# Moving the residual and output-bias addition off VectorE: ScalarE shift, a plain store, then accumulating stores from GpSimd

A Trainium2 kernel in raw Bass, reviewed for correctness before it was run.

## The reference

~~~python
import numpy as np
import jax
import jax.numpy as jnp
def _softmax(x, axis=-1):
    return jax.nn.softmax(x, axis=axis)
def _gelu(x):
    return jax.nn.gelu(x, approximate=True)
def _silu(x):
    return jax.nn.silu(x)
def _sigmoid(x):
    return jax.nn.sigmoid(x)
def _layernorm(x, axis=-1, eps=1e-5):
    m = jnp.mean(x, axis=axis, keepdims=True)
    v = jnp.var(x, axis=axis, keepdims=True)
    return (x - m) / jnp.sqrt(v + eps)
def _scatter_add(tgt, idx, src, axis=0):
    return tgt.at[idx].add(src)
def _segment_sum(src, seg, n):
    return jax.ops.segment_sum(src, seg, n)
kernel_name = 'mk_conv_seq_d1_conv_nchw512_abba49'
def setup_inputs(seed: int = 0):
    np.random.seed(seed)
    _w = jnp.asarray
    def _rec_inputs():
        import jax
        import jax.numpy as jnp
        _gk = jax.random.key(seed)
        x = 7.22e-05 + 1 * jax.random.normal(jax.random.fold_in(_gk, 1), (16, 512, 32, 32), jnp.float32)
        return x
    x = _rec_inputs()
    def _L0_conv_setup():
        import jax, jax.numpy as jnp
        import numpy as np
        import math
        B, C, H, W = (16, 512, 32, 32)
        GROUPS = 32
        EPS = 1e-05
        def group_norm(x, w, b):
            Bx, Cx, Hx, Wx = x.shape
            xg = x.reshape(Bx, GROUPS, Cx // GROUPS, Hx, Wx)
            mean = xg.mean(axis=(2, 3, 4), keepdims=True)
            var = xg.var(axis=(2, 3, 4), keepdims=True)
            xg = (xg - mean) * jax.lax.rsqrt(var + EPS)
            xn = xg.reshape(Bx, Cx, Hx, Wx)
            return xn * w[None, :, None, None] + b[None, :, None, None]
        key = jax.random.key(seed)
        ks = jax.random.split(key, 4)
        x = jax.random.normal(ks[0], (B, C, H, W), dtype=jnp.float32)
        gn_w = jnp.ones((C,), dtype=jnp.float32)
        gn_b = jnp.zeros((C,), dtype=jnp.float32)
        qkv_w = jax.random.normal(ks[1], (3 * C, C), dtype=jnp.float32) * (1.0 / math.sqrt(C))
        qkv_b = jnp.zeros((3 * C,), dtype=jnp.float32)
        out_w = jax.random.normal(ks[2], (C, C), dtype=jnp.float32) * (1.0 / math.sqrt(C))
        out_b = jnp.zeros((C,), dtype=jnp.float32)
        return {'x': x, 'gn_w': gn_w, 'gn_b': gn_b, 'qkv_w': qkv_w, 'qkv_b': qkv_b, 'out_w': out_w, 'out_b': out_b}
    _L0_conv_all = _L0_conv_setup()
    _L0_conv_in = {k: v for k, v in _L0_conv_all.items() if k in ('gn_w', 'gn_b', 'qkv_w', 'qkv_b', 'out_w', 'out_b', )}
    del _L0_conv_all
    return {
        "x": x,
        "L0_conv_gn_w": _L0_conv_in["gn_w"],
        "L0_conv_gn_b": _L0_conv_in["gn_b"],
        "L0_conv_qkv_w": _L0_conv_in["qkv_w"],
        "L0_conv_qkv_b": _L0_conv_in["qkv_b"],
        "L0_conv_out_w": _L0_conv_in["out_w"],
        "L0_conv_out_b": _L0_conv_in["out_b"],
    }
def reference(x, L0_conv_gn_w, L0_conv_gn_b, L0_conv_qkv_w, L0_conv_qkv_b, L0_conv_out_w, L0_conv_out_b):
    import jax
    import jax.numpy as jnp
    def _L0_conv_ref(x, gn_w, gn_b, qkv_w, qkv_b, out_w, out_b):
        import jax, jax.numpy as jnp
        import numpy as np
        import math
        B, C, H, W = (16, 512, 32, 32)
        GROUPS = 32
        EPS = 1e-05
        def group_norm(x, w, b):
            Bx, Cx, Hx, Wx = x.shape
            xg = x.reshape(Bx, GROUPS, Cx // GROUPS, Hx, Wx)
            mean = xg.mean(axis=(2, 3, 4), keepdims=True)
            var = xg.var(axis=(2, 3, 4), keepdims=True)
            xg = (xg - mean) * jax.lax.rsqrt(var + EPS)
            xn = xg.reshape(Bx, Cx, Hx, Wx)
            return xn * w[None, :, None, None] + b[None, :, None, None]
        Bx, Cx, Hx, Wx = x.shape
        N = Hx * Wx
        h = group_norm(x, gn_w, gn_b)
        hf = h.reshape(Bx, Cx, N)
        qkv = jnp.einsum('oc,bcn->bon', qkv_w, hf) + qkv_b[None, :, None]
        q, k, v = jnp.split(qkv, 3, axis=1)
        q = q.transpose(0, 2, 1)
        v = v.transpose(0, 2, 1)
        scale = 1.0 / math.sqrt(Cx)
        attn = jnp.einsum('bnc,bcm->bnm', q, k) * scale
        attn = jax.nn.softmax(attn, axis=-1)
        o = jnp.einsum('bnm,bmc->bnc', attn, v)
        o = o.transpose(0, 2, 1)
        o = jnp.einsum('oc,bcn->bon', out_w, o) + out_b[None, :, None]
        return x + o.reshape(Bx, Cx, Hx, Wx)
    def _gn(v, G=32, eps=1e-5):
        B_, C_, H_, W_ = v.shape
        g = v.reshape(B_, G, C_ // G, H_, W_)
        m = jnp.mean(g, axis=(2, 3, 4), keepdims=True)
        s = jnp.var(g, axis=(2, 3, 4), keepdims=True)
        return ((g - m) / jnp.sqrt(s + eps)).reshape(v.shape)
    def _ln_c(v, eps=1e-6):
        m = jnp.mean(v, axis=1, keepdims=True)
        s = jnp.var(v, axis=1, keepdims=True)
        return (v - m) / jnp.sqrt(s + eps)
    def _ln_t(v, eps=1e-5):
        m = jnp.mean(v, axis=-1, keepdims=True)
        s = jnp.var(v, axis=-1, keepdims=True)
        return (v - m) / jnp.sqrt(s + eps)
    def _to_tokens(v):
        B_, C_, H_, W_ = v.shape
        return v.reshape(B_, C_, H_ * W_).transpose(0, 2, 1)
    def _from_tokens(t, like):
        B_, C_, H_, W_ = like.shape
        return t.transpose(0, 2, 1).reshape(B_, C_, H_, W_)
    x = _L0_conv_ref(x, L0_conv_gn_w, L0_conv_gn_b, L0_conv_qkv_w, L0_conv_qkv_b, L0_conv_out_w, L0_conv_out_b)
    return x
_drawn_inputs = setup_inputs
def setup_inputs(seed=0):
    import zlib
    import numpy as np
    out = dict(_drawn_inputs(seed))
    spreads = {'L0_conv_gn_w': (1.0, 0.6),
     'L0_conv_gn_b': (0.0, 0.1),
     'L0_conv_qkv_b': (0.0, 0.1),
     'L0_conv_out_b': (0.0, 0.1)}
    factors = {}
    for name, (base, spread) in spreads.items():
        noise = np.random.default_rng([zlib.crc32(name.encode()), seed]).standard_normal(out[name].shape)
        drawn = base * np.exp(spread * noise) if base else spread * noise
        out[name] = jnp.asarray(drawn.astype(out[name].dtype))
    for name, factor in factors.items():
        out[name] = (out[name] * factor).astype(out[name].dtype)
    return out
~~~

## The kernel before

This version passed the check below.

~~~python
from contextlib import ExitStack
import numpy as np
import concourse.bass as bass
from concourse import mybir
FP32 = mybir.dt.float32
FP32R = mybir.dt.float32r
ALU = mybir.AluOpType
ACT = mybir.ActivationFunctionType
AX = mybir.AxisListType
P = 128
B, C, H, W = 16, 512, 32, 32
N = H * W
GROUPS = 32
EPS = 1e-5
SCALE = 1.0 / float(C) ** 0.5
CT = C // P
MT = N // P
HALF = 512
NB = N // HALF
DMA = 16
T0, S0, S1, V0, A0, UNITS = 0, 8, 16, 24, 32, 40
RING = 7
BQ, BK, BV, GW, GB, BO = (CT * i for i in range(6))
def attention_kernel(nc, x, wq, wk, wv, wo_t, cols, block_avg, ident, out):
    x_v = x.rearrange("b (k p) n -> b p k n", p=P)
    out_v = out.rearrange("b (k p) n -> b p k n", p=P)
    w_v = [[w.rearrange("(k p) n -> p k n", p=P) for w in pair] for pair in ((wk, wq), (wv, wo_t))]
    ctx = ExitStack()
    with ctx:
        def sb(name, shape, dt=FP32):
            return ctx.enter_context(nc.sbuf_tensor(name, shape, dt))
        def sem(name):
            return ctx.enter_context(nc.semaphore(name))
        xs = sb("xs", [P, 2, CT, N])
        h_hi, h_lo = (sb(f"h_{s}", [P, CT, N], FP32R) for s in ("hi", "lo"))
        tv_hi, tv_lo = (sb(f"tv_{s}", [P, CT * N], FP32R) for s in ("hi", "lo"))
        p_hi, p_lo = (sb(f"p_{s}", [P, NB, MT, HALF], FP32R) for s in ("hi", "lo"))
        g_hi, g_lo = (sb(f"g_{s}", [P, CT, C], FP32R) for s in ("hi", "lo"))
        u_hi, u_lo = (sb(f"u_{s}", [P, CT, C], FP32R) for s in ("hi", "lo"))
        stage = sb("stage", [P, MT, HALF])
        run_max, all_max, run_sum, all_sum, inv = (
            sb(n, [P, HALF]) for n in ("run_max", "all_max", "run_sum", "all_sum", "inv"))
        col = sb("col", [P, 6 * CT])
        avg = sb("avg", [P, P])
        eye = sb("eye", [P, 1, P])
        ones = sb("ones", [P, 1])
        stats = sb("stats", [P, CT, NB, 6])
        mv = sb("mv", [P, CT, 2])
        gmean, dmean, spread, veps, rstd, h_scale, shift, h_bias, minus_half = (
            sb(n, [P, CT]) for n in ("gmean", "dmean", "spread", "veps", "rstd", "h_scale", "shift", "h_bias",
                                     "minus_half"))
        key_raw, keybias = sb("key_raw", [P, MT]), sb("keybias", [P, MT])
        t_bias, k_dir, out_bias = (sb(n, [P, CT]) for n in ("t_bias", "k_dir", "out_bias"))
        bb, bb_sum, bqk = sb("bb", [P, CT]), sb("bb_sum", [P, 1]), sb("bqk", [P, 1])
        ring = ctx.enter_context(nc.psum_tensor("ring", [P, RING, HALF], FP32))
        small = ctx.enter_context(nc.psum_tensor("small", [P, HALF], FP32))
        ps_mean, ps_var, ps_ob = (small[:, c:c + CT] for c in (16, 24, 48))
        ps_kd, ps_tb = (ring[:, 6, c:c + CT] for c in (32, 40))
        t_hi, t_lo = (t[:, :].rearrange("p (k n) -> p k n", k=CT) for t in (tv_hi, tv_lo))
        v_hi, v_lo = (t[:, :].rearrange("p (m c) -> p m c", m=MT) for t in (tv_hi, tv_lo))
        raw = [xs[:, 1, :, :].rearrange("p k n -> p (k n)").rearrange("p (k n) -> p k n", k=MT), stage]
        w_hi, w_lo = ([t[:, w, :, :] for w in range(2)] for t in (p_hi, p_lo))
        weighted = [run_max, all_max, run_sum]
        chunk = all_sum
        later_full = stage[:, :, :].rearrange("p m n -> p (m n)").rearrange("p (k n) -> p k n", k=CT)
        def h_full(b):
            return later_full if b else xs[:, 1, :, :]
        def bank(u):
            return ring[:, (u + 1) % RING, :]
        s_col = sem("cols_loaded")
        s_avg, s_eye = sem("avg_loaded"), sem("eye_loaded")
        s_w = [[sem(f"weights{w}_loaded{k}") for k in range(CT)] for w in range(2)]
        s_x = [sem(f"x_loaded{k}") for k in range(CT)]
        s_stored = [sem(f"stored{k}") for k in range(CT)]
        s_ones, s_half = sem("ones_set"), sem("minus_half_set")
        s_whi = [sem(f"weights{w}_hi_done") for w in range(2)]
        s_wlo = [sem(f"weights{w}_lo_done") for w in range(2)]
        s_weighted = [sem(f"rows_weighted{v}") for v in range(3)]
        s_chunk = [None] + [sem(f"chunk_weighted{v}") for v in (1, 2)]
        s_prod = [sem(f"product{w}_done") for w in range(2)]
        s_prod_hi = [sem(f"product{w}_hi_done") for w in range(2)]
        s_prod_lo = [sem(f"product{w}_lo_done") for w in range(2)]
        s_bb, s_bqk = sem("bias_dot_step"), sem("bias_dot_done")
        s_vec, s_vec_sb = sem("weight_vector_done"), sem("weight_vectors_copied")
        s_unit = sem("unit_done")
        s_stats, s_aggr = sem("stats_done"), sem("channel_stats_done")
        s_mean, s_var = sem("group_mean_done"), sem("group_var_done")
        s_norm, s_rstd = sem("norm_step"), sem("rstd_done")
        s_hf, s_hhi, s_hlo = sem("h_full_done"), sem("h_hi_done"), sem("h_lo_done")
        s_dot, s_dotall = sem("key_dot_step"), sem("key_dot_all")
        s_kstep, s_kb = sem("keybias_step"), sem("keybias_done")
        s_thi, s_tlo = sem("t_hi_done"), sem("t_lo_done")
        s_vhi, s_vlo = sem("v_hi_done"), sem("v_lo_done")
        s_copied = sem("scores_copied")
        s_rmax, s_allmax = sem("max_step"), sem("max_all")
        s_sub, s_exp = sem("max_subtracted"), sem("exp_done")
        s_phi, s_plo = sem("p_hi_done"), sem("p_lo_done")
        s_rsum = [sem(f"sum_step{nb}") for nb in range(NB)]
        s_allsum, s_inv = sem("sum_all"), sem("inverse_done")
        s_scaled, s_result = sem("output_scaled"), sem("result_done")
        s_carrier = sem("wait_carrier")
        NORM = 8
        def lone_wait(eng, which, count):
            eng.wait_ge(which, count)
            eng.sem_inc(s_carrier, 1)
        block = ctx.enter_context(nc.Block())
        @block.sync
        def _(sp):
            for k in range(CT):
                for side in range(2):
                    sp.dma_start(raw[0][:, 2 * k + side, :], w_v[0][side][:, k, :]).then_inc(s_w[0][k], DMA)
                if k == 0:
                    sp.dma_start(col[:, :], cols).then_inc(s_col, DMA)
            for k in range(CT):
                sp.dma_start(xs[:, 0, k, :], x_v[0, :, k, :]).then_inc(s_x[k], DMA)
            sp.dma_start(avg[:, :], block_avg).then_inc(s_avg, DMA)
            for k in range(CT):
                for side in range(2):
                    sp.dma_start(raw[1][:, 2 * k + side, :], w_v[1][side][:, k, :]).then_inc(s_w[1][k], DMA)
            sp.dma_start(eye[:, 0, :], ident).then_inc(s_eye, DMA)
            sp.wait_ge(s_kb, 1)
            for k in range(CT):
                sp.dma_start(xs[:, 1, k, :], x_v[1, :, k, :]).then_inc(s_x[k], DMA)
            for b in range(B):
                par = b % 2
                for nb in range(NB):
                    for c in range(CT):
                        here = slice(nb * HALF, (nb + 1) * HALF)
                        sp.wait_ge(s_result, b * 8 + nb * CT + c + 1)
                        sp.dma_start(out_v[b, :, c, here], xs[:, par, c, here]).then_inc(s_stored[c], DMA)
                if b + 2 < B:
                    for k in range(CT):
                        sp.wait_ge(s_stored[k], (b + 1) * NB * DMA)
                        sp.dma_start(xs[:, par, k, :], x_v[b + 2, :, k, :]).then_inc(s_x[k], DMA)
            for k in range(CT):
                sp.wait_ge(s_stored[k], B * NB * DMA)
        @block.tensor
        def _(pe):
            def three(ps_out, st_hi, st_lo, m_hi, m_lo, first, last):
                nc.tensor.matmul(ps_out, st_hi, m_hi, start=first, stop=False)
                nc.tensor.matmul(ps_out, st_hi, m_lo, start=False, stop=False)
                return nc.tensor.matmul(ps_out, st_lo, m_hi, start=False, stop=last)
            def bank_free(u):
                b, j = divmod(u - RING, UNITS)
                if b < 0:
                    if u - RING < -CT:
                        pe.wait_ge(s_prod_lo[0], u + 2)
                    else:
                        pe.wait_ge(s_prod_lo[1], u - RING + CT + 1)
                elif j < S0:
                    pe.wait_ge(s_tlo, b * 8 + j + 1)
                elif j < V0:
                    pe.wait_ge(s_copied, b * 16 + j - S0 + 1)
                elif j < A0:
                    pe.wait_ge(s_vlo, b * 8 + j - V0 + 1)
                else:
                    pe.wait_ge(s_result, b * 8 + j - A0 + 1)
            def weight_vector(v, dst):
                pe.wait_ge(s_weighted[v], CT)
                for i in range(CT):
                    a = nc.tensor.matmul(dst[:, i:i + 1], weighted[v][:, i * P:(i + 1) * P], ones[:, :],
                                         start=True, stop=True)
                a.then_inc(s_vec, 1)
            def group_mean(n):
                pe.wait_ge(s_aggr, n * CT + CT)
                nc.tensor.matmul(ps_mean, avg[:, :], mv[:, :, 0], start=True, stop=True).then_inc(s_mean, 1)
            def group_var(n):
                pe.wait_ge(s_norm, n * NORM + 4)
                nc.tensor.matmul(ps_var, avg[:, :], spread[:, :], start=True, stop=True).then_inc(s_var, 1)
            for k in range(CT):
                pe.wait_ge(s_wlo[0], k + 1)
                for i in range(CT):
                    cs = slice(i * P, (i + 1) * P)
                    a = three(ring[:, i, :], w_hi[0][:, 2 * k, cs], w_lo[0][:, 2 * k, cs],
                              w_hi[0][:, 2 * k + 1, :], w_lo[0][:, 2 * k + 1, :], k == 0, k == CT - 1)
                    if k == CT - 1:
                        a.then_inc(s_prod[0], 1)
            pe.wait_ge(s_avg, DMA)
            group_mean(0)
            pe.wait_ge(s_ones, 1)
            weight_vector(0, ps_kd)
            weight_vector(1, ps_tb)
            group_var(0)
            pe.wait_ge(s_wlo[1], CT)
            for i in range(CT):
                cs = slice(i * P, (i + 1) * P)
                if i == 2:
                    pe.wait_ge(s_vec_sb, 2)
                if i == CT - 1:
                    pe.wait_ge(s_prod_lo[0], 1)
                for k in range(CT):
                    a = three(bank(i - CT), w_hi[1][:, 2 * k, cs], w_lo[1][:, 2 * k, cs],
                              w_hi[1][:, 2 * k + 1, :], w_lo[1][:, 2 * k + 1, :], k == 0, k == CT - 1)
                a.then_inc(s_prod[1], 1)
            def t_units(b):
                for j in range(NB * CT):
                    half, i = j // CT, j % CT
                    u = b * UNITS + T0 + j
                    here, cs = slice(half * HALF, (half + 1) * HALF), slice(i * P, (i + 1) * P)
                    bank_free(u)
                    if b == 0 and j == 0:
                        pe.wait_ge(s_prod_lo[0], CT)
                    for k in range(CT):
                        if j == 0:
                            pe.wait_ge(s_hlo, b * CT + k + 1)
                        a = three(bank(u), g_hi[:, k, cs], g_lo[:, k, cs], h_hi[:, k, here], h_lo[:, k, here],
                                  k == 0, k == CT - 1)
                    a.then_inc(s_unit, 1)
            def score_units(b, nb):
                here = slice(nb * HALF, (nb + 1) * HALF)
                for m in range(MT):
                    u = b * UNITS + (S0, S1)[nb] + m
                    ms = slice(m * P, (m + 1) * P)
                    bank_free(u)
                    if nb == 0 and m in (0, CT):
                        pe.wait_ge(s_tlo, b * 8 + m + CT)
                    if nb == 1 and b + 1 < B and m == 4:
                        group_mean(b + 1)
                    for k in range(CT):
                        a = three(bank(u), t_hi[:, k, ms], t_lo[:, k, ms], h_hi[:, k, here], h_lo[:, k, here],
                                  k == 0, k == CT - 1)
                    a.then_inc(s_unit, 1)
            def v_units(b):
                for m in range(MT):
                    u = b * UNITS + V0 + m
                    ms = slice(m * P, (m + 1) * P)
                    bank_free(u)
                    if b == 0 and m == 0:
                        pe.wait_ge(s_prod_lo[1], CT)
                    if b + 1 < B and m == 3:
                        group_var(b + 1)
                    for k in range(CT):
                        a = three(bank(u), h_hi[:, k, ms], h_lo[:, k, ms], u_hi[:, k, :], u_lo[:, k, :],
                                  k == 0, k == CT - 1)
                    a.then_inc(s_unit, 1)
            def output_units(b, nb):
                for c in range(CT):
                    u = b * UNITS + A0 + nb * CT + c
                    cs = slice(c * P, (c + 1) * P)
                    bank_free(u)
                    for m in range(MT):
                        if c == 0:
                            if nb == 0:
                                pe.wait_ge(s_vlo, b * 8 + m + 1)
                            pe.wait_ge(s_plo, b * 16 + nb * MT + m + 1)
                        a = three(bank(u), v_hi[:, m, cs], v_lo[:, m, cs], p_hi[:, nb, m, :], p_lo[:, nb, m, :],
                                  m == 0, m == MT - 1)
                    a.then_inc(s_unit, 1)
            for b in range(B):
                t_units(b)
                if b == 0:
                    weight_vector(2, ps_ob)
                score_units(b, 0)
                score_units(b, 1)
                v_units(b)
                output_units(b, 0)
                output_units(b, 1)
        @block.scalar
        def _(act):
            def weight_part(w, k):
                act.wait_ge(s_w[w][k], 2 * DMA)
                nc.scalar.activation(w_hi[w][:, 2 * k:2 * k + 2, :], raw[w][:, 2 * k:2 * k + 2, :],
                                     ACT.Copy).then_inc(s_whi[w], 1)
            def product_part(w, i, dst, src):
                act.wait_ge(s_prod[w], i + 1)
                nc.scalar.activation(dst[:, i, :], src, ACT.Identity).then_inc(s_prod_hi[w], 1)
            def h_part(n, k):
                nc.scalar.activation(h_hi[:, k, :], xs[:, n % 2, k, :], ACT.Identity, bias=h_bias[:, k:k + 1],
                                     scale=h_scale[:, k:k + 1]).then_inc(s_hhi, 1)
            def full_part(n, k):
                nc.scalar.activation(h_full(n)[:, k, :], xs[:, n % 2, k, :], ACT.Identity, bias=h_bias[:, k:k + 1],
                                     scale=h_scale[:, k:k + 1]).then_inc(s_hf, 1)
            for k in range(CT):
                weight_part(0, k)
            for k in range(CT):
                weight_part(1, k)
            for i in range(CT):
                product_part(0, i, g_hi, ring[:, i, :])
            act.wait_ge(s_norm, NORM)
            for k in range(CT):
                if k == 0:
                    act.wait_ge(s_wlo[0], CT)
                    act.wait_ge(s_weighted[0], CT)
                    act.wait_ge(s_weighted[1], CT)
                full_part(0, k)
                h_part(0, k)
            for i in range(CT):
                product_part(1, i, u_hi, bank(i - CT))
            act.wait_ge(s_vec_sb, 2)
            def copy_scores(b, nb, m):
                u = b * UNITS + (S0, S1)[nb] + m
                act.wait_ge(s_unit, u + 1)
                if nb == 1:
                    act.wait_ge(s_plo, b * 16 + max(m, 1) + 1)
                elif m == 0:
                    act.wait_ge(s_kb, b + 1)
                    if b == 0:
                        act.wait_ge(s_weighted[2], CT)
                nc.scalar.activation(stage[:, m, :], bank(u), ACT.Identity,
                                     bias=keybias[:, m:m + 1]).then_inc(s_copied, 1)
            def exponential(b, nb, m):
                act.wait_ge(s_sub, b * 16 + nb * MT + m + 1)
                nc.scalar.activation(stage[:, m, :], stage[:, m, :], ACT.Exp, scale=SCALE).then_inc(s_exp, 1)
            def p_part(b, nb, m):
                act.wait_ge(s_exp, b * 16 + nb * MT + m + 1)
                nc.scalar.activation(p_hi[:, nb, m, :], stage[:, m, :], ACT.Copy).then_inc(s_phi, 1)
            def v_part(b, m):
                u = b * UNITS + V0 + m
                act.wait_ge(s_unit, u + 1)
                nc.scalar.activation(v_hi[:, m, :], bank(u), ACT.Identity).then_inc(s_vhi, 1)
            for b in range(B):
                for j in range(NB * CT):
                    half, i = j // CT, j % CT
                    u = b * UNITS + T0 + j
                    act.wait_ge(s_unit, u + 1)
                    nc.scalar.activation(t_hi[:, i, half * HALF:(half + 1) * HALF], bank(u), ACT.Identity,
                                         bias=t_bias[:, i:i + 1]).then_inc(s_thi, 1)
                for m in range(MT):
                    copy_scores(b, 0, m)
                for m in range(MT):
                    exponential(b, 0, m)
                    p_part(b, 0, m)
                    if m >= 2:
                        copy_scores(b, 1, m - 2)
                copy_scores(b, 1, MT - 2)
                copy_scores(b, 1, MT - 1)
                v_part(b, 0)
                v_part(b, 1)
                for m in range(MT):
                    exponential(b, 1, m)
                    if m + 2 < MT:
                        v_part(b, m + 2)
                    p_part(b, 1, m)
                if b + 1 < B:
                    act.wait_ge(s_norm, (b + 1) * NORM + NORM)
                    for k in range(CT):
                        h_part(b + 1, k)
                    act.wait_ge(s_rsum[1], (b + 1) * 3)
                    act.wait_ge(s_plo, (b + 1) * 16)
                    for k in range(CT):
                        full_part(b + 1, k)
        @block.gpsimd
        def _(pool):
            nc.gpsimd.memset(minus_half[:, :], -0.5).then_inc(s_half, 1)
            pool.wait_ge(s_half, 1)
            pool.wait_ge(s_bb, 2)
            nc.gpsimd.partition_all_reduce(bqk[:, :], bb_sum[:, :], P, bass.bass_isa.ReduceOp.add).then_inc(s_bqk, 1)
            def weighted_rows(v, w, side, bias, k):
                pool.wait_ge(s_w[w][k], 2 * DMA)
                rows, by = raw[w][:, 2 * k + side, :], col[:, bias + k:bias + k + 1].to_broadcast([P, C])
                if k == 0:
                    nc.gpsimd.tensor_tensor(weighted[v][:, :], rows, by, ALU.mult).then_inc(s_weighted[v], 1)
                else:
                    pool.wait_ge(s_weighted[v], k)
                    nc.gpsimd.tensor_tensor(chunk[:, :], rows, by, ALU.mult).then_inc(s_chunk[v], 1)
                    pool.wait_ge(s_chunk[v], k)
                    nc.gpsimd.tensor_tensor(weighted[v][:, :], weighted[v][:, :], chunk[:, :],
                                            ALU.add).then_inc(s_weighted[v], 1)
            def inverse_deviation(n):
                pool.wait_ge(s_norm, n * NORM + 5)
                nc.gpsimd.tensor_tensor(rstd[:, :], veps[:, :], minus_half[:, :], ALU.pow).then_inc(s_rstd, 1)
            pool.wait_ge(s_col, DMA)
            for k in range(CT):
                weighted_rows(1, 0, 1, BK, k)
            inverse_deviation(0)
            for k in range(CT):
                weighted_rows(2, 1, 1, BV, k)
            def key_dot_all(b):
                lone_wait(pool, s_dot, (b + 1) * CT)
                nc.gpsimd.partition_all_reduce(h_full(b)[:, 1, :], h_full(b)[:, 0, :], P,
                                               bass.bass_isa.ReduceOp.add).then_inc(s_dotall, 1)
            def max_all(b, nb):
                lone_wait(pool, s_rmax, b * 14 + (nb + 1) * 7)
                nc.gpsimd.partition_all_reduce(all_max[:, :], run_max[:, :], P,
                                               bass.bass_isa.ReduceOp.max).then_inc(s_allmax, 1)
            def sum_all(b, nb):
                lone_wait(pool, s_rsum[nb], (b + 1) * (7, 3)[nb])
                nc.gpsimd.partition_all_reduce(all_sum[:, :], run_sum[:, :], P,
                                               bass.bass_isa.ReduceOp.add).then_inc(s_allsum, 1)
            key_dot_all(0)
            for b in range(B):
                max_all(b, 0)
                max_all(b, 1)
                sum_all(b, 0)
                if b + 1 < B:
                    inverse_deviation(b + 1)
                pool.wait_ge(s_inv, b * 2 + 1)
                sum_all(b, 1)
                if b + 1 < B:
                    key_dot_all(b + 1)
        @block.vector
        def _(dve):
            nc.vector.memset(ones[:, :], 1.0).then_inc(s_ones, 1)
            dve.wait_ge(s_col, DMA)
            nc.vector.tensor_tensor(bb[:, :], col[:, BQ:BQ + CT], col[:, BK:BK + CT], ALU.mult).then_inc(s_bb, 1)
            dve.wait_ge(s_bb, 1)
            nc.vector.tensor_reduce(bb_sum[:, :], bb[:, :], AX.X, ALU.add).then_inc(s_bb, 1)
            def weight_rest(w, k):
                dve.wait_ge(s_whi[w], k + 1)
                here = slice(2 * k, 2 * k + 2)
                nc.vector.tensor_tensor(w_lo[w][:, here, :], raw[w][:, here, :], w_hi[w][:, here, :].bitcast(FP32),
                                        ALU.subtract).then_inc(s_wlo[w], 1)
            def weighted_rows(k):
                rows, by = raw[0][:, 2 * k, :], col[:, BQ + k:BQ + k + 1]
                if k == 0:
                    a = nc.vector.tensor_scalar(weighted[0][:, :], rows, by, None, ALU.mult)
                else:
                    dve.wait_ge(s_weighted[0], k)
                    a = nc.vector.scalar_tensor_tensor(weighted[0][:, :], rows, by, weighted[0][:, :], ALU.mult,
                                                       ALU.add)
                a.then_inc(s_weighted[0], 1)
            def product_rest(w, i, dst_lo, dst_hi, src):
                dve.wait_ge(s_prod_hi[w], i + 1)
                nc.vector.tensor_tensor(dst_lo[:, i, :], src, dst_hi[:, i, :].bitcast(FP32),
                                        ALU.subtract).then_inc(s_prod_lo[w], 1)
            def stats_part(n, q):
                k, half = q // NB, q % NB
                if half == 0:
                    dve.wait_ge(s_x[k], (n + 1) * DMA)
                nc.vector.bn_stats(stats[:, k, half, :],
                                   xs[:, n % 2, k, half * HALF:(half + 1) * HALF]).then_inc(s_stats, 1)
            def stats_close(n):
                lone_wait(dve, s_stats, (n + 1) * (CT * NB))
                for k in range(CT):
                    nc.vector.bn_aggr(mv[:, k, :], stats[:, k, :, :].rearrange("p s e -> p (s e)")).then_inc(s_aggr, 1)
            def about_mean(n):
                at = n * NORM
                dve.wait_ge(s_mean, n + 1)
                nc.vector.tensor_copy(gmean[:, :], ps_mean).then_inc(s_norm, 1)
                nc.vector.tensor_tensor(dmean[:, :], ps_mean, mv[:, :, 0], ALU.subtract).then_inc(s_norm, 1)
                dve.wait_ge(s_norm, at + 2)
                nc.vector.tensor_tensor(shift[:, :], dmean[:, :], dmean[:, :], ALU.mult).then_inc(s_norm, 1)
                dve.wait_ge(s_norm, at + 3)
                nc.vector.tensor_tensor(spread[:, :], shift[:, :], mv[:, :, 1], ALU.add).then_inc(s_norm, 1)
            def variance(n):
                dve.wait_ge(s_var, n + 1)
                nc.vector.tensor_scalar(veps[:, :], ps_var, EPS, None, ALU.add).then_inc(s_norm, 1)
            def affine(n):
                dve.wait_ge(s_rstd, n + 1)
                nc.vector.tensor_tensor(h_scale[:, :], rstd[:, :], col[:, GW:GW + CT], ALU.mult).then_inc(s_norm, 1)
                dve.wait_ge(s_norm, n * NORM + 6)
                nc.vector.tensor_tensor(shift[:, :], h_scale[:, :], gmean[:, :], ALU.mult).then_inc(s_norm, 1)
                dve.wait_ge(s_norm, n * NORM + 7)
                nc.vector.tensor_tensor(h_bias[:, :], col[:, GB:GB + CT], shift[:, :], ALU.subtract).then_inc(s_norm, 1)
            def h_rest(n, k):
                dve.wait_ge(s_hf, n * CT + k + 1)
                dve.wait_ge(s_hhi, n * CT + k + 1)
                nc.vector.tensor_tensor(h_lo[:, k, :], h_full(n)[:, k, :], h_hi[:, k, :].bitcast(FP32),
                                        ALU.subtract).then_inc(s_hlo, 1)
            def key_dot(n, k):
                acc = h_full(n)[:, 0, :]
                if k == 0:
                    a = nc.vector.tensor_scalar(acc, acc, k_dir[:, 0:1], None, ALU.mult)
                else:
                    dve.wait_ge(s_dot, n * CT + k)
                    a = nc.vector.scalar_tensor_tensor(acc, h_full(n)[:, k, :], k_dir[:, k:k + 1], acc, ALU.mult,
                                                       ALU.add)
                a.then_inc(s_dot, 1)
            def key_bias(n):
                own = h_full(n)[:, 2, :].rearrange("p (m q) -> p m q", m=MT)
                dve.wait_ge(s_dotall, n + 1)
                nc.vector.tensor_tensor(own, h_full(n)[:, 1, :].rearrange("p (m q) -> p m q", m=MT),
                                        eye[:, :, :].to_broadcast([P, MT, P]), ALU.mult).then_inc(s_kstep, 1)
                dve.wait_ge(s_kstep, n * 2 + 1)
                nc.vector.tensor_reduce(key_raw[:, :], own, AX.X, ALU.add).then_inc(s_kstep, 1)
                dve.wait_ge(s_kstep, n * 2 + 2)
                nc.vector.tensor_scalar(keybias[:, :], key_raw[:, :], bqk[:, :], None, ALU.add).then_inc(s_kb, 1)
            for k in range(CT):
                weight_rest(0, k)
                weighted_rows(k)
            for q in range(CT * NB):
                stats_part(0, q)
            stats_close(0)
            weight_rest(1, 0)
            about_mean(0)
            weight_rest(1, 1)
            variance(0)
            weight_rest(1, 2)
            affine(0)
            weight_rest(1, 3)
            dve.wait_ge(s_vec, 2)
            nc.vector.tensor_copy(k_dir[:, :], ps_kd).then_inc(s_vec_sb, 1)
            nc.vector.tensor_copy(t_bias[:, :], ps_tb).then_inc(s_vec_sb, 1)
            for i in range(CT):
                product_rest(0, i, g_lo, g_hi, ring[:, i, :])
            for k in range(CT):
                h_rest(0, k)
            dve.wait_ge(s_vec_sb, 2)
            for i in range(CT):
                product_rest(1, i, u_lo, u_hi, bank(i - CT))
                key_dot(0, i)
            dve.wait_ge(s_eye, DMA)
            dve.wait_ge(s_bqk, 1)
            def t_rest(b, j):
                half, i = j // CT, j % CT
                here = slice(half * HALF, (half + 1) * HALF)
                dve.wait_ge(s_thi, b * 8 + j + 1)
                nc.vector.scalar_tensor_tensor(t_lo[:, i, here], bank(b * UNITS + T0 + j), t_bias[:, i:i + 1],
                                               t_hi[:, i, here].bitcast(FP32), ALU.add,
                                               ALU.subtract).then_inc(s_tlo, 1)
            def v_rest(b, m):
                dve.wait_ge(s_vhi, b * 8 + m + 1)
                nc.vector.tensor_tensor(v_lo[:, m, :], bank(b * UNITS + V0 + m), v_hi[:, m, :].bitcast(FP32),
                                        ALU.subtract).then_inc(s_vlo, 1)
            def max_step(b, nb, m):
                dve.wait_ge(s_copied, b * 16 + nb * MT + m + 1)
                so_far = stage[:, 0, :]
                if m > 1:
                    dve.wait_ge(s_rmax, b * 14 + nb * 7 + m - 1)
                    so_far = run_max[:, :]
                nc.vector.tensor_tensor(run_max[:, :], so_far, stage[:, m, :], ALU.max).then_inc(s_rmax, 1)
            def subtract_max(b, nb, m):
                if m == 0:
                    dve.wait_ge(s_allmax, b * 2 + nb + 1)
                nc.vector.tensor_tensor(stage[:, m, :], stage[:, m, :], all_max[:, :], ALU.subtract).then_inc(s_sub, 1)
            def sum_step(b, m):
                dve.wait_ge(s_exp, b * 16 + m + 1)
                so_far = stage[:, 0, :]
                if m > 1:
                    dve.wait_ge(s_rsum[0], b * 7 + m - 1)
                    so_far = run_sum[:, :]
                nc.vector.tensor_tensor(run_sum[:, :], so_far, stage[:, m, :], ALU.add).then_inc(s_rsum[0], 1)
            def sum_tree(b):
                dve.wait_ge(s_plo, (b + 1) * 16)
                nc.vector.tensor_tensor(stage[:, 0:4, :], stage[:, 0:4, :], stage[:, 4:8, :],
                                        ALU.add).then_inc(s_rsum[1], 1)
                dve.wait_ge(s_rsum[1], b * 3 + 1)
                nc.vector.tensor_tensor(stage[:, 0:2, :], stage[:, 0:2, :], stage[:, 2:4, :],
                                        ALU.add).then_inc(s_rsum[1], 1)
                dve.wait_ge(s_rsum[1], b * 3 + 2)
                dve.wait_ge(s_allsum, b * 2 + 1)
                nc.vector.tensor_tensor(run_sum[:, :], stage[:, 0, :], stage[:, 1, :], ALU.add).then_inc(s_rsum[1], 1)
            def p_rest(b, nb, m):
                dve.wait_ge(s_phi, b * 16 + nb * MT + m + 1)
                nc.vector.tensor_tensor(p_lo[:, nb, m, :], stage[:, m, :], p_hi[:, nb, m, :].bitcast(FP32),
                                        ALU.subtract).then_inc(s_plo, 1)
            def inverse(b, nb):
                dve.wait_ge(s_allsum, b * 2 + nb + 1)
                nc.vector.reciprocal(inv[:, :], all_sum[:, :]).then_inc(s_inv, 1)
            def scale_output(b, nb, c):
                at = bank(b * UNITS + A0 + nb * CT + c)
                dve.wait_ge(s_inv, b * 2 + nb + 1)
                dve.wait_ge(s_unit, b * UNITS + A0 + nb * CT + c + 1)
                nc.vector.tensor_tensor(at, at, inv[:, :], ALU.mult).then_inc(s_scaled, 1)
            def add_input(b, nb, c):
                at = bank(b * UNITS + A0 + nb * CT + c)
                dve.wait_ge(s_scaled, b * 8 + CT * nb + c + 1)
                here = xs[:, b % 2, c, nb * HALF:(nb + 1) * HALF]
                nc.vector.scalar_tensor_tensor(here, at, out_bias[:, c:c + 1], here, ALU.add,
                                               ALU.add).then_inc(s_result, 1)
            for b in range(B):
                more = b + 1 < B
                for j in range(NB * CT):
                    if b > 0 and j == 0:
                        scale_output(b - 1, 1, 3)
                        add_input(b - 1, 1, 3)
                    t_rest(b, j)
                    if j == 1:
                        key_bias(b)
                if b == 0:
                    dve.wait_ge(s_vec, 3)
                    nc.vector.tensor_tensor(out_bias[:, :], ps_ob, col[:, BO:BO + CT], ALU.add).then_inc(s_vec_sb, 1)
                for m in range(1, MT):
                    max_step(b, 0, m)
                    if more and m < MT - 1:
                        stats_part(b + 1, m - 1)
                if more:
                    stats_part(b + 1, 6)
                    stats_part(b + 1, 7)
                    stats_close(b + 1)
                for m in range(MT):
                    subtract_max(b, 0, m)
                    if m >= 2:
                        sum_step(b, m - 1)
                    if m >= 1:
                        p_rest(b, 0, m - 1)
                    if m >= 4:
                        max_step(b, 1, m - 3)
                    if more and m == 5:
                        about_mean(b + 1)
                sum_step(b, MT - 1)
                p_rest(b, 0, MT - 1)
                for m in range(MT - 3, MT):
                    max_step(b, 1, m)
                v_rest(b, 0)
                v_rest(b, 1)
                for m in range(MT):
                    subtract_max(b, 1, m)
                    if m >= 1:
                        p_rest(b, 1, m - 1)
                    if m + 2 < MT:
                        v_rest(b, m + 2)
                    if more and m == 2:
                        variance(b + 1)
                    if more and m == 6:
                        affine(b + 1)
                p_rest(b, 1, MT - 1)
                inverse(b, 0)
                sum_tree(b)
                if b == 0:
                    dve.wait_ge(s_vec_sb, 3)
                for c in range(CT):
                    scale_output(b, 0, c)
                    if more:
                        h_rest(b + 1, c)
                    add_input(b, 0, c)
                    if more and c >= 1:
                        key_dot(b + 1, c - 1)
                if more:
                    key_dot(b + 1, 3)
                inverse(b, 1)
                for c in range(CT if not more else CT - 1):
                    scale_output(b, 1, c)
                    add_input(b, 1, c)
def kernel(x, L0_conv_gn_w, L0_conv_gn_b, L0_conv_qkv_w, L0_conv_qkv_b, L0_conv_out_w, L0_conv_out_b):
    import concourse.bacc as bacc
    from concourse.bass_utils import run_bass_kernel_spmd
    rows = np.concatenate([np.asarray(a).reshape(-1, P) for a in
                           (L0_conv_qkv_b, L0_conv_gn_w, L0_conv_gn_b, L0_conv_out_b)])
    arrays = {
        "x_in": np.ascontiguousarray(x).reshape(B, C, N),
        "wq": np.ascontiguousarray(L0_conv_qkv_w[0:C]),
        "wk": np.ascontiguousarray(L0_conv_qkv_w[C:2 * C]),
        "wv": np.ascontiguousarray(L0_conv_qkv_w[2 * C:3 * C]),
        "wo_t": np.ascontiguousarray(np.asarray(L0_conv_out_w).T),
        "cols": np.ascontiguousarray(rows.T),
        "block_avg": np.kron(np.eye(P * GROUPS // C), np.full((C // GROUPS,) * 2, GROUPS / C)).astype(np.float32),
        "ident": np.eye(P, dtype=np.float32),
    }
    nc = bacc.Bacc("TRN2", target_bir_lowering=False, num_devices=1, dynamic_dma_scratch_size=1024)
    ins = [nc.dram_tensor(n, a.shape, mybir.dt.from_np(a.dtype), kind="ExternalInput").ap() for n, a in arrays.items()]
    out = nc.dram_tensor("out", (B, C, N), FP32, kind="ExternalOutput").ap()
    attention_kernel(nc, *ins, out)
    r = run_bass_kernel_spmd(nc, [arrays], core_ids=[0])
    return r.results[0]["out"].reshape(B, C, H, W)
~~~

## The change

The residual and output bias no longer cost VectorE a second pass per output unit. ScalarE adds `out_bias` to the input tile in place and SyncE stores that to `out`. VectorE then writes the normalised attention output over the same tile, and GpSimd adds it to `out` with an accumulating DMA. This halves VectorE's work in the output phase and frees each PSUM bank after one instruction.

~~~diff
--- before.py
+++ after.py
@@ -96,9 +96,11 @@
         s_sub, s_exp = sem("max_subtracted"), sem("exp_done")
         s_phi, s_plo = sem("p_hi_done"), sem("p_lo_done")
         s_rsum = [sem(f"sum_step{nb}") for nb in range(NB)]
         s_allsum, s_inv = sem("sum_all"), sem("inverse_done")
-        s_scaled, s_result = sem("output_scaled"), sem("result_done")
+        s_shifted = sem("input_shifted")
+        s_sent = [sem(f"shifted_input_stored{k}") for k in range(CT)]
+        s_result = sem("result_done")
         s_carrier = sem("wait_carrier")
         NORM = 8
         def lone_wait(eng, which, count):
             eng.wait_ge(which, count)
@@ -122,13 +124,11 @@
             for k in range(CT):
                 sp.dma_start(xs[:, 1, k, :], x_v[1, :, k, :]).then_inc(s_x[k], DMA)
             for b in range(B):
                 par = b % 2
-                for nb in range(NB):
-                    for c in range(CT):
-                        here = slice(nb * HALF, (nb + 1) * HALF)
-                        sp.wait_ge(s_result, b * 8 + nb * CT + c + 1)
-                        sp.dma_start(out_v[b, :, c, here], xs[:, par, c, here]).then_inc(s_stored[c], DMA)
+                for k in range(CT):
+                    sp.wait_ge(s_shifted, b * CT + k + 1)
+                    sp.dma_start(out_v[b, :, k, :], xs[:, par, k, :]).then_inc(s_sent[k], DMA)
                 if b + 2 < B:
                     for k in range(CT):
                         sp.wait_ge(s_stored[k], (b + 1) * NB * DMA)
                         sp.dma_start(xs[:, par, k, :], x_v[b + 2, :, k, :]).then_inc(s_x[k], DMA)
@@ -307,8 +307,13 @@
             def v_part(b, m):
                 u = b * UNITS + V0 + m
                 act.wait_ge(s_unit, u + 1)
                 nc.scalar.activation(v_hi[:, m, :], bank(u), ACT.Identity).then_inc(s_vhi, 1)
+            def shift_input(b, k):
+                if b == 0 and k == 0:
+                    act.wait_ge(s_vec_sb, 3)
+                here = xs[:, b % 2, k, :]
+                nc.scalar.activation(here, here, ACT.Identity, bias=out_bias[:, k:k + 1]).then_inc(s_shifted, 1)
             for b in range(B):
                 for j in range(NB * CT):
                     half, i = j // CT, j % CT
                     u = b * UNITS + T0 + j
@@ -316,8 +321,10 @@
                     nc.scalar.activation(t_hi[:, i, half * HALF:(half + 1) * HALF], bank(u), ACT.Identity,
                                          bias=t_bias[:, i:i + 1]).then_inc(s_thi, 1)
                 for m in range(MT):
                     copy_scores(b, 0, m)
+                    if m < CT:
+                        shift_input(b, m)
                 for m in range(MT):
                     exponential(b, 0, m)
                     p_part(b, 0, m)
                     if m >= 2:
@@ -376,8 +383,15 @@
             def sum_all(b, nb):
                 lone_wait(pool, s_rsum[nb], (b + 1) * (7, 3)[nb])
                 nc.gpsimd.partition_all_reduce(all_sum[:, :], run_sum[:, :], P,
                                                bass.bass_isa.ReduceOp.add).then_inc(s_allsum, 1)
+            def add_output(b, nb, c):
+                here = slice(nb * HALF, (nb + 1) * HALF)
+                if nb == 0:
+                    pool.wait_ge(s_sent[c], (b + 1) * DMA)
+                pool.wait_ge(s_result, b * 8 + nb * CT + c + 1)
+                nc.gpsimd.dma_start(out_v[b, :, c, here], xs[:, b % 2, c, here],
+                                    accum_op=ALU.add).then_inc(s_stored[c], DMA)
             key_dot_all(0)
             for b in range(B):
                 max_all(b, 0)
                 max_all(b, 1)
@@ -385,10 +399,14 @@
                 if b + 1 < B:
                     inverse_deviation(b + 1)
                 pool.wait_ge(s_inv, b * 2 + 1)
                 sum_all(b, 1)
+                for c in range(CT):
+                    add_output(b, 0, c)
                 if b + 1 < B:
                     key_dot_all(b + 1)
+                for c in range(CT):
+                    add_output(b, 1, c)
         @block.vector
         def _(dve):
             nc.vector.memset(ones[:, :], 1.0).then_inc(s_ones, 1)
             dve.wait_ge(s_col, DMA)
@@ -537,24 +555,19 @@
             def inverse(b, nb):
                 dve.wait_ge(s_allsum, b * 2 + nb + 1)
                 nc.vector.reciprocal(inv[:, :], all_sum[:, :]).then_inc(s_inv, 1)
             def scale_output(b, nb, c):
-                at = bank(b * UNITS + A0 + nb * CT + c)
                 dve.wait_ge(s_inv, b * 2 + nb + 1)
+                if nb == 0:
+                    dve.wait_ge(s_sent[c], (b + 1) * DMA)
                 dve.wait_ge(s_unit, b * UNITS + A0 + nb * CT + c + 1)
-                nc.vector.tensor_tensor(at, at, inv[:, :], ALU.mult).then_inc(s_scaled, 1)
-            def add_input(b, nb, c):
-                at = bank(b * UNITS + A0 + nb * CT + c)
-                dve.wait_ge(s_scaled, b * 8 + CT * nb + c + 1)
-                here = xs[:, b % 2, c, nb * HALF:(nb + 1) * HALF]
-                nc.vector.scalar_tensor_tensor(here, at, out_bias[:, c:c + 1], here, ALU.add,
-                                               ALU.add).then_inc(s_result, 1)
+                nc.vector.tensor_tensor(xs[:, b % 2, c, nb * HALF:(nb + 1) * HALF],
+                                        bank(b * UNITS + A0 + nb * CT + c), inv[:, :], ALU.mult).then_inc(s_result, 1)
             for b in range(B):
                 more = b + 1 < B
                 for j in range(NB * CT):
                     if b > 0 and j == 0:
                         scale_output(b - 1, 1, 3)
-                        add_input(b - 1, 1, 3)
                     t_rest(b, j)
                     if j == 1:
                         key_bias(b)
                 if b == 0:
@@ -596,23 +609,19 @@
                         affine(b + 1)
                 p_rest(b, 1, MT - 1)
                 inverse(b, 0)
                 sum_tree(b)
-                if b == 0:
-                    dve.wait_ge(s_vec_sb, 3)
                 for c in range(CT):
                     scale_output(b, 0, c)
                     if more:
                         h_rest(b + 1, c)
-                    add_input(b, 0, c)
                     if more and c >= 1:
                         key_dot(b + 1, c - 1)
                 if more:
                     key_dot(b + 1, 3)
                 inverse(b, 1)
                 for c in range(CT if not more else CT - 1):
                     scale_output(b, 1, c)
-                    add_input(b, 1, c)
 def kernel(x, L0_conv_gn_w, L0_conv_gn_b, L0_conv_qkv_w, L0_conv_qkv_b, L0_conv_out_w, L0_conv_out_b):
     import concourse.bacc as bacc
     from concourse.bass_utils import run_bass_kernel_spmd
     rows = np.concatenate([np.asarray(a).reshape(-1, P) for a in
~~~

## The check

The check is the build for the chip, then a run in the instruction-level simulator with its race detector on. The run must end, and the outputs must be finite and agree with the reference within bounds. The ways it can end:

A. it passes
B. a data race: two accesses to the same memory (SBUF, PSUM or DRAM) that nothing orders, a PSUM bank conflict among them
C. a semaphore race: a wait that different increments can meet, or an increment or clear that is not ordered with a wait and can change what the wait sees
D. deadlock or hang: instructions wait on each other for ever, whether the build finds the cycle, the simulator stops, or the run times out
E. NaN or inf turns up in an output or on the way
F. wrong values: finite, but they differ from the reference by more than the check allows
G. a read of memory that was never written or still holds another tile's data, or an access out of bounds
H. the build refuses the kernel: no space, an operand or instruction that the hardware rules do not allow, or a check of the builder such as low-precision accumulation
I. the chip stops the program with an error

## The review, before the run

**`xs[:, par, k, :]`, the reused tile.** Its order per batch is load, statistics and `h_part`/`full_part` reads, shift in place, SP store, VectorE overwrite, GpSimd DMA, reload.
- Shift after reads: `shift_input(b, 0)` follows `copy_scores(b, 0, 0)`, which waits `s_kb >= b + 1`. That count follows `s_dotall`, `s_dot`, and the `s_hf`/`s_hhi` waits in `h_rest`. The raw input is therefore no longer needed.
- Store after shift: `sp.wait_ge(s_shifted, b * CT + k + 1)`, with four in-order ACT increments per batch.
- Overwrite after store: `dve.wait_ge(s_sent[c], (b + 1) * DMA)` for `nb == 0`. The second half follows in VectorE order, and the store covered both halves.
- DMA after overwrite: `pool.wait_ge(s_result, b * 8 + nb * CT + c + 1)`.
- Reload after DMA: `s_stored[k] >= (b + 1) * NB * DMA`, which is 32 per batch from two accumulating DMAs.

**`out` in DRAM.** The Trainium skill, "DMA: Bandwidth & Descriptors", says an accumulate reads its destination and later writes it with nothing holding the bytes between. Here the plain store is complete first, because GpSimd waits `s_sent[c]` before the `nb == 0` add and the `nb == 1` add follows it. The halves are disjoint and each byte receives one add. The same page limits accumulate to GpSimd, which is the issuer.

**Counts that could mix batches.** For b <= 13, SP issues the stores of b+1 only after its `s_stored` waits for b. GpSimd's adds for b+1 wait on those stores, so they cannot fill batch b's count. After b = 14 there is no such wait, but the last wait is the total, 16·2·16 = 512. For `s_sent` at b = 14, the b = 15 store needs `s_shifted`. That follows `s_kb` 16 and `key_dot_all(15)`, which GpSimd runs after its `s_sent` waits of batch 14.

**Deadlock.** GpSimd runs `sum_all(b,1)`, the first four adds, `key_dot_all(b+1)`, then the last four. The first adds need `scale_output(b,0,c)`, whose neighbours on VectorE wait only on ACT and on VectorE's own earlier instructions. `add_output(b,1,3)` needs the `scale_output` deferred to trip b+1, which precedes `key_bias(b+1)`. The `key_dot_all` it needs is already issued. `max_all(b+1,0)` comes afterwards. SP's wait on `s_stored` has no path back to itself.

**PSUM.** Output units are released by `s_result`, which now follows the only reader of the bank. There are still eight increments per batch in unit order, so `bank_free` is right. `tensor_tensor` has one PSUM and one SBUF input and writes fp32 to SBUF.

**Lost `s_scaled` waits.** They also drained VectorE. One exposed case is `inv`: at b = 15, `inverse(15,1)` follows `scale_output(15,0,3)` with no wait on it. This is write after read on one in-order engine. The passing version already has that pattern where `key_dot(0,0)` overwrites what `h_rest(0,0)` read. Every VectorE read after write keeps its own wait, among them `s_inv`, `s_dot`, `s_rsum`, `s_norm`, `s_kstep`.

**`out_bias`.** It moves to ACT behind `s_vec_sb >= 3`. VectorE increments that after `s_vec` 3, and PE reaches `weight_vector(2, ps_ob)` before the first score unit. No cycle follows.

**Numerics.** (x + bias) + o replaces (o + bias) + x, all fp32. Only rounding changes.

**Resources.** There are about 76 semaphores and no new SBUF tile.

**Least trust.** `dynamic_dma_scratch_size=1024` was set when GpSimd issued no DMA; now it issues 128. At 16 bytes per descriptor, 1024 bytes per partition holds 64. One [128, 512] DMA puts eight data descriptors and one completion on each engine, perhaps 17 reads if the accumulate reads its destination separately. One DMA fits. Several in flight would have to wait for room, and a stricter build limit cannot be excluded from the code. SBUF use is near 219 of 224 KiB, so the small value is deliberate.

Chances: A 71%, B 7%, C 3%, D 6%, E 1%, F 2%, G 1%, H 7%, I 2%.

Forecast: A.

## The result

The version failed with a data race.

~~~text
RaceCondition: Single-core race (core 0)
WRITE(inv) without proper synchronization with prior op READ(inv) which is DVE instruction #1829, but this WRITE is only synchronized with DVE instructions through #1825.
Prior Instruction I-17830 : DVE TensorTensor wait:S[unit_done]>=636 out=[dt.float32@xs_set+7168:[[8192, 128], [1, 512]]] in=[dt.float32@ring_set+3072:[[3584, 128], [1, 512]], dt.float32@inv_set:[[512, 128], [1, 512]]] op=AluOpType.mult  update:S[result_done]++1
Current Instruction I-17832 : DVE Reciprocal wait:S[sum_all]>=32 out=[dt.float32@inv_set:[[512, 128], [1, 512]]] in=[dt.float32@all_sum_set:[[512, 128], [1, 512]]]  update:S[inverse_done]++1
~~~

## The repair

A later version passed the same check. Against the failing version:

~~~diff
--- before.py
+++ after.py
@@ -554,6 +554,8 @@
                                         ALU.subtract).then_inc(s_plo, 1)
             def inverse(b, nb):
                 dve.wait_ge(s_allsum, b * 2 + nb + 1)
+                if b + nb > 0:
+                    dve.wait_ge(s_result, b * 8 + nb * CT)
                 nc.vector.reciprocal(inv[:, :], all_sum[:, :]).then_inc(s_inv, 1)
             def scale_output(b, nb, c):
                 dve.wait_ge(s_inv, b * 2 + nb + 1)
~~~

## Why

**The fault.** `inverse(b, 1)` overwrites the `inv` that the four `scale_output(b, 0, c)` instructions before it read. In the last batch no wait orders it after those readers.

The message names the trip.
- `wait:S[sum_all]>=32` is `dve.wait_ge(s_allsum, b * 2 + nb + 1)` with b = 15, nb = 1.
- `wait:S[unit_done]>=636` is `b * UNITS + A0 + nb * CT + c + 1` = 600 + 32 + 0 + 3 + 1, so the reader is `scale_output(15, 0, 3)`.
- The output offset 7168 agrees: 4096 for buffer 1 plus 3 · 1024 for c = 3.

"Through #1825" can also be counted out.
- `s_allsum` reaches 32 after `sum_all(15, 1)`, which waits for `s_rsum[1]` at 16 · 3 = 48. That is the third add of `sum_tree(15)`.
- With `more` false, the next VectorE compute instructions are the four `scale_output(15, 0, c)`. If the last is #1829, the third add is #1825.
- The waits of those four, on `s_inv`, `s_sent` and `s_unit`, reach no later VectorE instruction.

**Why only the last batch.** For b ≤ 14, `key_dot(b + 1, 3)` waits on `s_dot` for `key_dot(b + 1, 2)`, which is issued after `scale_output(b, 0, 3)`. Completion of the later instruction covers the earlier read. At b = 15 there is no `key_dot`.

In the version before, `add_input(b, nb, c)` waited `s_scaled >= b * 8 + CT * nb + c + 1`. So `add_input(15, 0, 3)` waited for the reader itself before `inverse(15, 1)`. The change removed `add_input` together with that wait.

For nb = 0, `inverse(b, 0)` overwrites what `scale_output(b - 1, 1, 3)` read. `max_step(b, 0, 2)` waits on `max_step(b, 0, 1)`, which comes after that reader, so this overwrite was already ordered.

**The repair.** The line that removes the race is `dve.wait_ge(s_result, b * 8 + nb * CT)`. At b = 15, nb = 1 it waits for 124 = 120 + 4, the increments of all four `scale_output(15, 0, c)`. Those increments sit on the instructions that read `inv`, so this is a true order on the readers and not a way round the check. They come earlier in the same stream, so the wait cannot block for ever.

The guard `if b + nb > 0` only skips a wait for 0. By the orders above, the wait is redundant on every trip except b = 15, nb = 1. A wait on that trip alone should be enough (not run).

The accumulating DMAs, the `s_sent` chain, `shift_input` and `dynamic_dma_scratch_size=1024` have no part in the fault. The repair leaves them alone and that version passes.

**Not settled.** The repaired version still lets `key_dot(b + 1, 0)` overwrite the rows that `h_rest(b + 1, 0)` read, with no wait found that orders the two, and it passes. That pair differs from the failing one in at least two visible ways. The overwriter also reads the tile in place, and other VectorE instructions stand between. Which of these makes the checker accept it, if either does, is not shown.

## On a chip

Harm on a chip is not shown. The Trainium skill's page "VectorE: DVE Perf Modes" says an instruction that is not held may start before the previous one has finished, but the stale data it measures is read after write; it gives no measurement of a write overtaking an earlier instruction's read. Whether the reciprocal's writes could reach `inv` before the preceding multiply has read it is therefore open.

## The review in hindsight

The review found the exact pair and trip: "at b = 15, `inverse(15,1)` follows `scale_output(15,0,3)` with no wait on it." It then closed the suspicion and forecast A, leaving B at 7%.

The step that went wrong is "This is write after read on one in-order engine. The passing version already has that pattern where `key_dot(0,0)` overwrites what `h_rest(0,0)` read." It assumed that in-order issue satisfies the race detector, and that one accepted pair proves the rule for all.

The precedent was not the same pattern. Between `h_rest(0,0)` and `key_dot(0,0)` stand three more `h_rest` calls and `product_rest(1,0)`, and `key_dot(0,0)` reads the tile it overwrites. `inverse(15,1)` directly follows the last reader and does not read `inv`. Comparing the two pairs line by line would have shown this.

The version before held the better precedent. There `add_input(15,0,3)` waited on `s_scaled` for the very reader, so this overwrite had been ordered and the change took the order away. "Every VectorE read after write keeps its own wait" is true but does not cover write after read.

The least trust went to the DMA scratch size, which the repaired version leaves at 1024 and which passed.

## What to carry to other kernels

When a change deletes an instruction together with its wait, list every later overwrite on that engine that the wait also ordered, write after read included. Do this separately for the first and last trips, where optional work such as the next batch's `key_dot` falls away and takes its waits with it. Off TensorE, do not rely on program order within one engine, or on a similar pair that passed. Here a wait on the readers' own completion count closed the gap.
